# Attention, routed and shared experts, and a lookup-table feed-forward layer

A Trainium2 kernel in raw Bass, and a series of changes to it. Each change is traced through the code, then its result is given.

The kernel runs 1024 tokens, in four batches of 256, through a normalised attention stage, a shared expert with eight routed experts, a second attention stage and a feed-forward layer whose weights are decoded from a table. Each engine has its own in-order program, and semaphores such as `qk_sb`, `sc_mm` and `xn_ok` carry every dependency between engines. Eight PSUM banks (`hb`, `yb`, `tb`, `rb`) are reused by successive stages under names such as `sc_banks`, `lt_banks` and `ct_banks`. The experts run as units of nine steps: `first` writes the ring `hb`, and `second` trails it by two steps and accumulates in `yb`. ScalarE and the vector engine empty the banks into SBUF, while GpSimd computes inverse deviations, splits weights, and gathers and scatters rows.

## The inputs

The reference program's inputs, by name, type and shape:

~~~text
x: float32 [4, 256, 256]
ctx_512: float32 [4, 256, 64]
mask_SxS2_bk1: bool [256, 256]
mask_BxS2_bf0: bool [4, 256]
L0_xattn_W_k: float32 [64, 64]
L0_xattn_b_k: float32 [64]
L0_xattn_ln_gamma: float32 [256]
L0_xattn_ln_beta: float32 [256]
L0_ffn_gate_w: float32 [256, 8]
L0_ffn_w1: float32 [8, 256, 1024]
L0_ffn_b1: float32 [8, 1024]
L0_ffn_w2: float32 [8, 1024, 256]
L0_ffn_b2: float32 [8, 256]
L0_ffn_wd: float32 [8, 256, 32]
L0_ffn_wu: float32 [8, 32, 256]
L0_ffn_sw1: float32 [256, 1024]
L0_ffn_sb1: float32 [1024]
L0_ffn_sw2: float32 [1024, 256]
L0_ffn_sb2: float32 [256]
L0_ffn_swd: float32 [256, 32]
L0_ffn_swu: float32 [32, 256]
L1_xattn_Wq: float32 [64, 64]
L1_xattn_bq: float32 [64]
L1_xattn_Wk: float32 [64, 64]
L1_xattn_bk: float32 [64]
L1_ffn_lut: float32 [16]
L1_ffn_gate_idx: int32 [688, 256]
L1_ffn_up_idx: int32 [688, 256]
L1_ffn_down_idx: int32 [256, 688]
~~~

## The kernel

This version passes the check below. Parts that the changes do not touch are left out, as marked.

~~~python
from contextlib import ExitStack
import concourse.bass as bass
from concourse import mybir
F32 = mybir.dt.float32
F32R = mybir.dt.float32r
BF16 = mybir.dt.bfloat16
I32 = mybir.dt.int32
U32 = mybir.dt.uint32
U8 = mybir.dt.uint8
ALU = mybir.AluOpType
ACT = mybir.ActivationFunctionType
AX = mybir.AxisListType
P = 128
B, S, D = 4, 256, 256
NTOK = B * S
T = NTOK // P
HT = T // 2
DK = D // P
H = 64
E, TOPK, RANK = 8, 2, 32
HID = 1024
CAP = int(NTOK * 1.25 / E)
SLOTS = TOPK * CAP
NF = HID // P
STEPS = NF + 1
UNITS = E + 2
UTOK = NTOK // 2
AHEAD = 6
LAG = 2
RING = 3
INTER, LUTN = 688, 16
NG = -(-INTER // P)
LASTG = INTER - (NG - 1) * P
FULL = INTER - LASTG
GATE0, UP0, BOTH0, DOWN0 = 0, DK * FULL, 2 * DK * FULL, 2 * DK * FULL + DK * P
GRING, GLAG = 4, 3
LUTW = DOWN0 + NG * D
JOBS = E
JW = LUTW // JOBS
JOPS = 21
BIG = 1.0e6
LOWEST = -3.4028235e38
CONSTS = 10
NCH = -(-SLOTS // P)
HT2 = T // 2 * TOPK
MAPW = E * NCH
def program(nc, t):
    ctx = ExitStack()
    with ctx:
        def sb(name, shape, dt=F32):
            return ctx.enter_context(nc.sbuf_tensor(name, shape, dt))
        def sem(name):
            return ctx.enter_context(nc.semaphore(name))
        ident = sb("ident", [P, P])
# ... lines 55 to 68 left out
        qk_form = sb("qk_form", [H + 1, H + 1])
        gamma = sb("gamma", [P, S])
        beta = sb("beta", [P, S])
        gate_w = sb("gate_w", [P, DK, E])
# ... lines 73 to 156 left out
        hb = [ctx.enter_context(nc.psum_tensor(f"hb{i}", [P, 512], F32)) for i in range(RING)]
        yb = [ctx.enter_context(nc.psum_tensor(f"yb{i}", [P, 512], F32)) for i in range(2)]
        tb = [ctx.enter_context(nc.psum_tensor(f"tb{i}", [P, 512], F32)) for i in range(2)]
        rb = ctx.enter_context(nc.psum_tensor("rb", [P, 512], F32))
        down_banks = (rb, yb[0])
        ffn_banks = (hb[0], hb[1], hb[2], yb[1])
        sc_banks = (hb[1], yb[0], hb[2], yb[1])
        lt_banks = (rb, tb[0])
        ct_banks = (rb, tb[1])
        parts = [bank[:, 0:HT * E].rearrange("p (t e) -> p t e", e=E) for bank in ct_banks]
        counts = [bank[:, P:P + HT * TOPK * E] for bank in ct_banks]
        maps = [bank[:, S:S + 2 * MAPW] for bank in ct_banks]
        third_map = tb[1][:, S + P:S + P + 2 * E]
        x3n_ok = sem("x3n_ok")
        x_in = [sem(f"x_in{b}") for b in range(B)]
        ctx_in = sem("ctx_in")
        qk_in = sem("qk_in")
        ln_in = sem("ln_in")
        gate_in = sem("gate_in")
        mask_in = sem("mask_in")
        lut_in = sem("lut_in")
        bias_in = sem("bias_in")
        raw1_in = [sem(f"raw1_in{q}") for q in range(3)]
        raw2_in = [[sem(f"raw2_in{p}_{q}") for q in range(3)] for p in range(2)]
        idx_in = sem("idx_in")
        xg_in = [sem(f"xg_in{q}") for q in range(2)]
        spare_zero = sem("spare_zero")
        xn_kept = sem("xn_kept")
        y_out = [sem(f"y_out{q}") for q in range(2)]
        x_kept = sem("x_kept")
        x_back = [sem(f"x_back{b}") for b in range(B)]
# ... lines 188 to 201 left out
        kv_mm = sem("kv_mm")
        kv_sb = sem("kv_sb")
        p_ok = sem("p_ok")
        pT_mm = sem("pT_mm")
# ... lines 206 to 267 left out
        def third(pack, src, q):
            return pack[src, :, q * 3 * D:(q + 1) * 3 * D].rearrange("p (s n) -> p s n", n=D)
        def blocks_of(shared):
            return UTOK // P if shared else SLOTS // P
        def hidden(s, shared, turn):
            if shared:
                at = turn * NF * SLOTS + s % RING * UTOK
                return h32[:, at:at + UTOK]
            at = (turn * NF + s) * SLOTS
            return h32[:, at:at + SLOTS]
        def product(r):
            return h32[:, r * 2 * S:r * 2 * S + S]
        def gate_of(r):
            return h32[:, r * 2 * S + S:(r + 1) * 2 * S]
        def u_is(u, n):
            return isinstance(u, int) and u == n
        def exp_rows(which, b):
            if which == 0 or b < 2:
                return sm[:, b % 2, :, :]
            return xg[:, b - 2, 0:2, 0:S]
        def squares_to(b):
            return sm[:, b, :, :] if b < 2 else scores[:, 2 * b:2 * b + 2, :]
        def columns_of(shared):
            return UTOK if shared else SLOTS
        @block.sync
        def _(sp):
# ... lines 294 to 299 left out
            sp.dma_start(proj_qk[:, :, :], t["projqk"]).then_inc(qk_in, 16)
            sp.dma_start(gamma[:, :], t["gamma"]).then_inc(ln_in, 16)
            sp.dma_start(beta[:, :], t["beta"]).then_inc(ln_in, 16)
            sp.dma_start(gate_w[:, :, :], t["gate_w"].rearrange("(k p) e -> p k e", p=P)).then_inc(gate_in, 16)
            for q in range(3):
# ... lines 305 to 328 left out
            def keep_rows(half):
                ts = slice(HT * half, HT * half + HT)
                rows = t["xnorm"][UTOK * half:UTOK * half + UTOK, :]
                sp.wait_ge(xn_ok, HT * half + HT)
                sp.dma_start(rows.rearrange("(i p) d -> p i d", p=P), xn[:, ts, :]).then_inc(xn_kept, 16)
            def keep_x(half):
                ts = slice(HT * half, HT * half + HT)
                rows = t["xacc"][UTOK * half:UTOK * half + UTOK, :]
                sp.dma_start(rows.rearrange("(i p) d -> p i d", p=P), x[:, ts, :]).then_inc(x_kept, 16)
# ... lines 338 to 344 left out
            def load_codes(job):
                sp.wait_ge(lk, job * JOPS - JOPS + 4)
                at = slice(job * JW, job * JW + JW) if isinstance(job, int) else bass.ds(job * JW, JW)
                sp.dma_start(idx32[:, :], t["idx"][:, at]).then_inc(idx_in, 16)
# ... lines 349 to 366 left out
        def _(gp):
# ... lines 368 to 375 left out
            def powers(stage, b):
                ts = slice(2 * b, 2 * b + 2)
                done["vare"] += 1
                gp.wait_ge(vare_ok, done["vare"])
                gp.tensor_tensor(rstd[:, stage, ts], vare[:, stage, ts], minus_half[:, :], ALU.pow)\
                    .then_inc(rstd_ok[stage], 1)
            def inv_std(stage, b, eps):
                ts = slice(2 * b, 2 * b + 2)
                gp.wait_ge(mv_ok[stage], 2 * b + 2)
                gp.tensor_scalar(vare[:, stage, ts], mv[:, stage, ts, 1], eps, None, ALU.add).then_inc(vare_ok, 1)
                powers(stage, b)
            def inv_sim(b):
                ts = slice(2 * b, 2 * b + 2)
                gp.wait_ge(ssq_ok, 2 * b + 2)
                gp.tensor_scalar(vare[:, 1, ts], ssq[:, ts], 1.0 / S, S * 1e-6 * S * S, ALU.mult, ALU.add)\
                    .then_inc(vare_ok, 1)
                powers(1, b)
            gp.memset(ones[:, :], 1.0).then_inc(consts_ok, 1)
            def count_up(dst, step, n, base=0, lane=0):
                gp.iota(dst, pattern=[[step, n]], base=base, channel_multiplier=lane,
                        allow_small_or_imprecise_dtypes=True).then_inc(consts_ok, 1)
# ... lines 397 to 405 left out
            gp.affine_select(out=before[:, :], in_=before[:, :], compare_op=ALU.is_gt, fill=0.0,
                             base=0, pattern=[[1, P]], channel_multiplier=-1).then_inc(consts_ok, 1)
            inv_std(0, 0, 1e-5)
            gp.wait_ge(consts_ok, CONSTS)
            gp.wait_ge(zero_ok, 1)
# ... lines 411 to 421 left out
            gp.memset(low_third[H + RANK:H + RANK + 1, :, :], 1.0).then_inc(ones_row, 1)
            gp.wait_ge(ones_row, 6)
            inv_std(0, 1, 1e-5)
            def split_lo(j, slot):
                gp.wait_ge(w_hi_ok, j + 1)
                gp.tensor_tensor(w_lo[:, slot, :], raw1[:, slot, :], w_hi[:, slot, :].bitcast(F32), ALU.subtract)\
                    .then_inc(w_lo_ok, 1)
            inv_std(0, 2, 1e-5)
            inv_std(0, 3, 1e-5)
            for b in range(3):
                inv_sim(b)
            inv_std(2, 0, 1e-5)
            inv_sim(3)
            inv_std(2, 1, 1e-5)
            gp.wait_ge(xn_ok, HT)
            for j in range(AHEAD):
                split_lo(j, j)
            inv_std(2, 2, 1e-5)
            inv_std(2, 3, 1e-5)
            def gather(u, turn):
                if u == 1:
                    gp.wait_ge(row_ok, 1)
                    gp.wait_ge(xn_kept, 32)
                    gp.wait_ge(spare_zero, 32)
                if u > 2:
                    gp.wait_ge(xT_mm, u)
                for c in range(3):
                    n = min(P, SLOTS - c * P)
                    gp.indirect_dma_start(xg[0:n, turn, c, :], None, t["xnorm"],
                                          bass.IndirectOffsetOnAxis(ap=row_of[0:n, u - 1, c:c + 1], axis=0))\
                        .then_inc(xg_in[turn], 16)
            acc_third = t["xacc"].rearrange("r (h d) -> (r h) d", d=P)
            def scatter_y(u, turn):
                if u_is(u, 1):
                    gp.wait_ge(third_row_ok, 1)
                else:
                    gp.wait_ge(y_out[0], u * 32 - 32)
                    gp.wait_ge(y_out[1], u * 16 - 16)
                gp.wait_ge(y_read, u * 3 - 1)
                gp.wait_ge(x_kept, 32)
                for c in range(2):
                    gp.indirect_dma_start(t["xacc"], bass.IndirectOffsetOnAxis(ap=row_of[:, u - 1, c:c + 1], axis=0),
                                          ysb[:, c, :], None, compute_op=ALU.add).then_inc(y_out[0], 16)
                gp.wait_ge(y_read, u * 3)
                gp.indirect_dma_start(acc_third, bass.IndirectOffsetOnAxis(ap=third_row[:, u - 1:u], axis=0),
                                      ysb[:, 2, 0:P], None, compute_op=ALU.add).then_inc(y_out[1], 16)
            gather(1, 1)
            gather(2, 0)
# ... lines 470 to 492 left out
        def _(pe):
            def keep_busy(n, bank):
                for _ in range(n):
                    pe.matmul(bank[:, S:2 * S], idle_rows[:, 0:P], idle_rows[:, :], start=True, stop=True)
# ... lines 497 to 499 left out
            def values(half):
                for j in range(HT * half, HT * half + HT):
                    mm = pe.matmul((hb[2], rb)[half][:, j * H:(j + 1) * H],
                                   ctxT[:, j * P:(j + 1) * P], projw[:, :], start=True, stop=True)
                mm.then_inc(kv_mm, 1)
            def project(n):
                pe.wait_ge(ctxc_ok, 2 * n + 2)
                pe.matmul(hb[2 * n][0:H, :], projw[0:H, :], ctxc[:, n * 512:(n + 1) * 512], start=True, stop=True)\
                    .then_inc(kvT_mm, 1)
# ... lines 509 to 519 left out
            def mix(b):
                pe.wait_ge(pT_sb, b + 1)
                pe.wait_ge(kv_sb, b // 2 + 1)
                if b >= 2:
                    pe.wait_ge(outT_sb, b - 1)
# ... lines 525 to 528 left out
            def similar(b):
                pe.wait_ge(outT_sb, b + 1)
                pe.wait_ge(kvT_sb, 1 if b < 2 else 2)
                if b == RING:
                    pe.wait_ge(sm_in, 2)
# ... lines 534 to 537 left out
            values(0)
            keep_busy(5, yb[1])
            project(0)
            transpose_p(0)
# ... lines 542 to 548 left out
            pe.wait_ge(qk_in, 16)
            pe.wait_ge(kv_sb, 2)
            pe.matmul(rb[0:H + 1, 0:H + 1], proj_qk[:, 0, :], proj_qk[:, 1, :], start=True, stop=True)\
                .then_inc(form_mm, 1)
            project(1)
            mix(2)
            transpose_p(3)
            similar(2)
            mix(3)
            similar(3)
            pe.wait_ge(pT_sb, B)
            pe.wait_ge(outT_sb, B)
            pe.wait_ge(form_sb, 1)
            for n in range(2):
                pe.matmul(tb[n][0:H + 1, :], qk_form[:, :], ctxT[:, n * 512:(n + 1) * 512],
                          start=True, stop=True).then_inc(qk_mm, 1)
            def score(b):
                if b == 0:
                    pe.wait_ge(sm_in, 4)
                elif b == 2:
                    pe.wait_ge(sm_in, 6)
                pe.wait_ge(qk_sb, b // 2 + 1)
                for i in range(2):
                    mm = pe.matmul(sc_banks[b][:, i * S:(i + 1) * S], qkT[:, b * S + i * P:b * S + (i + 1) * P],
                                   ctxT[:, b * S:(b + 1) * S], start=True, stop=True)
                mm.then_inc(sc_mm, 1)
            def transpose_rows(rows, blocks, width):
                for k in range(DK):
                    for c in range(blocks):
                        n = min(P, width - c * P)
                        mm = pe.transpose(tb[k][:, c * P:c * P + n], rows(c)[0:n, k * P:(k + 1) * P],
                                          ident[0:n, 0:n])
                mm.then_inc(xT_mm, 1)
            def token_rows(half):
                pe.wait_ge(xn_ok, HT * half + HT)
                if half:
                    pe.wait_ge(xT_lo_ok, 1)
                transpose_rows(lambda c: xn[:, HT * half + c, :], HT, UTOK)
            def logits_of(half):
                pe.wait_ge(xT_lo_ok, half + 1)
                for n in range(2 * DK):
                    k, a = n % DK, (xT_hi, xT_lo)[n // DK]
                    mm = pe.matmul(lt_banks[half][:, :], gate_parts[:, k, :], a[:, half, k, :],
                                   start=(n == 0), stop=(n == 3))
                mm.then_inc(logitsT_mm, 1)
            def logits_rows(half):
                pe.wait_ge(logitsT_sb, half + 1)
                pe.wait_ge(both_ok, 1)
                for j in range(HT):
                    at = (HT * half + j) * P
                    mm = pe.matmul(ct_banks[half][:, j * E:(j + 1) * E], logitsT[:, at:at + P], both_parts[:, :],
                                   start=True, stop=True)
                mm.then_inc(logits_mm, 1)
            def count(half):
# ... lines 603 to 608 left out
                for j in range(last + 1):
                    to = max(j + 1 - t0, 0)
                    src = onehot[:, j, :, :].rearrange("p k e -> p (k e)").unsqueeze(1)
                    mm = pe.matmul(counts[half][:, to * w:], ones[:, :], src.broadcast_to([P, HT - to, w]),
                                   start=False, stop=(j == last), skip_group_check=True)
                mm.then_inc(counts_mm, 1)
            def slot_map(half):
                pe.wait_ge(map_in_ok, half + 1)
                for n in range(HT2):
                    mm = pe.matmul(maps[half], lane_oh[half][:, n, :], map_in[half][:, n, :, :].rearrange("p v m -> p (v m)"),
                                   start=(n == 0), stop=(n == HT2 - 1))
                mm.then_inc(map_mm, 1)
            def third_rows():
                pe.wait_ge(map_read, 2)
                last = map_sum.rearrange("p (n c) -> p n c", c=NCH)[:, :, NCH - 1]
                for half in range(2):
                    mm = pe.matmul(third_map[half * H:(half + 1) * H, :], ident[:, 0:H], last, start=True, stop=True)
                mm.then_inc(third_map_mm, 1)
            score(0)
            score(1)
            pe.wait_ge(qk_sb, 2)
            pe.wait_ge(kv_sb, 2)
            pe.wait_ge(consts_ok, CONSTS)
            pe.wait_ge(xn_ok, 2)
            keep_busy(3, rb)
            token_rows(0)
            score(2)
            score(3)
            pe.wait_ge(gate_ok, 2)
            logits_of(0)
            pe.wait_ge(sm_in, 2 * B)
            def first(g, u, s, shared, turn):
                pe.wait_ge(w_lo_ok, g + 1)
                if u_is(u, 0) and s in (1, 2):
                    pe.wait_ge(sc_sb, 2 * s - 1)
                if s > RING:
                    pe.wait_ge(h32_ok, u * NF + s - RING)
                elif s == RING:
                    if shared:
                        pe.wait_ge(low32_ok, u + 1)
                    else:
                        pe.wait_ge(low_third_ok, u)
                elif not u_is(u, 0):
                    pe.wait_ge(h32_ok, u * NF + s - RING + 1)
                n = columns_of(shared)
                terms = [(w, a, k) for k in range(DK) for w, a in ((w_hi, xT_hi), (w_lo, xT_hi), (w_hi, xT_lo))]
                for i, (w, a, k) in enumerate(terms):
                    mm = pe.matmul(hb[s % RING][:, 0:n], w[:, s, k * P:(k + 1) * P], a[:, turn, k, 0:n],
                                   start=(i == 0), stop=(i == len(terms) - 1))
                mm.then_inc(mm1, 1)
            def second(u, s, shared, turn, loads=None, blocks=None):
                if loads is not None and s % 3 == 0:
                    pe.wait_ge(raw2_in[turn][s // 3], loads)
                if s > 0:
                    pe.wait_ge(h32_ok, u * NF + s)
                else:
                    pe.wait_ge(up_ok, u + 1)
                    pe.wait_ge(low_ok, u + 1)
                for c in blocks or range(blocks_of(shared)):
                    rows = slice(c * P, (c + 1) * P)
                    if s > 0:
                        h, w = hidden(s - 1, shared, turn)[:, rows], raw2[:, turn, s, :]
                    else:
                        h, w = lowrank[:, rows], w_up[:, :]
                    mm = pe.matmul(yb[c // 2][:, (c % 2) * D:(c % 2 + 1) * D], h, w,
# ... lines 674 to 676 left out
            def third_block(u, turn):
# ... lines 678 to 683 left out
                for s in range(STEPS):
                    for half in range(2):
                        mm = pe.matmul(yb[1][half * H:(half + 1) * H, 0:P],
                                       hidden(s - 1, False, turn)[:, rows] if s > 0 else low_third[:, turn, :],
                                       raw2[:, turn, s, half * P:(half + 1) * P],
                                       start=(s == 0), stop=(s == STEPS - 1), skip_group_check=True)
                mm.then_inc(third_mm, 1)
            def unit(u, turn, shared=False, after_shared=False, rows=None):
                pe.wait_ge(xT_lo_ok, u + 2 if not shared or u else 1)
                loads = (u - turn) * 8 + 16
                for s in range(STEPS):
                    g = u * STEPS + s
                    first(g, u, s, shared, turn)
                    if u_is(u, 0):
                        if s == 3:
                            count(0)
# ... lines 700 to 702 left out
                        elif s == 5:
                            logits_of(1)
                        elif s == 6:
                            count(1)
                        elif s == 7:
                            slot_map(1)
                        elif s == 8:
                            third_rows()
                    if s == LAG + 1:
                        if after_shared:
                            pe.wait_ge(shared_read, 2)
                        elif u_is(u, 0):
                            pe.wait_ge(sc_sb, B)
                        elif shared:
                            pe.wait_ge(y_read, u * 3 - 3)
                        else:
                            pe.wait_ge(y_read, u * 3 - 4)
                        second(u, 0, shared, turn, loads)
                    if s == 4 and u_is(u, 0):
                        second(u, s - LAG, shared, turn, loads, range(2, 4))
                    elif s > LAG:
                        second(u, s - LAG, shared, turn, loads)
                    elif s < LAG and (not isinstance(u, int) or u > 1):
                        second(u - 1, STEPS + s - LAG, after_shared, 1 - turn)
                        if s == LAG - 1 and not after_shared:
                            third_block(u - 1, 1 - turn)
                    if rows is not None and s == 5:
                        rows(u + 1, 1 - turn)
                    if u_is(u, 0):
                        if s == 0:
                            logits_rows(0)
                        elif s == 5:
                            logits_rows(1)
                        elif s == 6:
                            slot_map(0)
            def expert_rows(u, turn):
                pe.wait_ge(xT_lo_ok, u + 1)
                if u_is(u, 1):
                    pe.wait_ge(third_row_ok, 1)
                if isinstance(u, int):
                    pe.wait_ge(xg_in[turn], 48 * ((u + 1) // 2))
                else:
                    pe.wait_ge(xg_in[turn], (u + turn) * 24)
                transpose_rows(lambda c: xg[:, turn, c, :], 3, SLOTS)
            def shared_rows(u, turn):
                pe.wait_ge(xT_lo_ok, u + 1)
                transpose_rows(lambda c: xn[:, 4 + c, :], 4, UTOK)
            pe.wait_ge(ones_row, 6)
# ... lines 751 to 760 left out
            def transpose_x3(b):
                pe.wait_ge(x3n_ok, 2 * b + 2)
                if b < 2:
                    pe.wait_ge(xT_lo_ok, E + 3)
                else:
                    pe.wait_ge(x3T_lo, b - 1)
                for i in range(2):
# ... lines 768 to 791 left out
            def down(b, f):
# ... lines 793 to 798 left out
                K = P if f < NG - 1 else LASTG
# ... lines 800 to 811 left out
            for n in range(B * NG + GLAG):
                if n < B * NG:
                    gate_up(n // NG, n % NG)
                if n >= GLAG:
                    down((n - GLAG) // NG, (n - GLAG) % NG)
                if n % NG == 4 and n // NG + 1 < B:
                    transpose_x3(n // NG + 1)
        @block.scalar
        def _(act):
            def copy(dst, src, scale=1.0):
                return act.activation(dst, src, ACT.Copy, scale=scale)
            def pT_copy(b):
                act.wait_ge(pT_mm, b + 1)
                if b >= 2:
                    act.wait_ge(outT_mm, b - 1)
                copy(pT[:, b % 2, :, :], tb[b % 2][:, :].rearrange("p (k s) -> p k s", k=2)).then_inc(pT_sb, 1)
            def outT_copy(b):
                act.wait_ge(outT_mm, b + 1)
                if b >= 2:
                    act.wait_ge(sim_mm, b - 1)
                copy(outT[:, b % 2, :], yb[b % 2][0:H, 0:S]).then_inc(outT_sb, 1)
            def exps(which, b):
                for i in range(2):
                    tile = 2 * b + i
                    act.wait_ge(nmx_ok, 2 * (which * B + b) + i + 1)
                    row = exp_rows(which, b)[:, i, :]
                    act.activation(row, row, ACT.Exp, bias=nmx[:, which, tile:tile + 1],
                                   scale=rstd[:, 3, tile:tile + 1] if which else 1.0, accum_out=esum[:, which, tile:tile + 1]).then_inc(exp_ok, 1)
            def split_hi(j, slot, u):
                act.wait_ge(raw1_in[slot // 3], u * 16 + 16)
                if not isinstance(j, int) or j >= STEPS:
                    act.wait_ge(mm1, j - STEPS + 1)
                copy(w_hi[:, slot, :], raw1[:, slot, :]).then_inc(w_hi_ok, 1)
            def squares(b):
                act.wait_ge(sim_mm, b + 1)
                for i in range(2):
                    tile = 2 * b + i
                    act.activation(squares_to(b)[:, i, :], hb[b % RING][:, i * S:(i + 1) * S], ACT.Square,
                                   accum_out=ssq[:, tile:tile + 1]).then_inc(ssq_ok, 1)
            def values_copy(half):
                act.wait_ge(kv_mm, half + 1)
                tiles = slice(HT * half, HT * half + HT)
                copy(kv[:, tiles, :], (hb[2], rb)[half][:, :].rearrange("p (t h) -> p t h", h=H)[:, tiles, :])\
                    .then_inc(kv_sb, 1)
            def kvT_copy(n):
                act.wait_ge(kvT_mm, n + 1)
                copy(kvT[:, n * 512:(n + 1) * 512], hb[2 * n][0:H, :]).then_inc(kvT_sb, 1)
            values_copy(0)
            kvT_copy(0)
            pT_copy(0)
            values_copy(1)
            outT_copy(0)
            pT_copy(1)
            squares(0)
            outT_copy(1)
            pT_copy(2)
            squares(1)
            act.wait_ge(form_mm, 1)
            copy(qk_form[:, :], rb[0:H + 1, 0:H + 1]).then_inc(form_sb, 1)
            kvT_copy(1)
            outT_copy(2)
            pT_copy(3)
            exps(0, 0)
            outT_copy(3)
            squares(2)
            exps(0, 1)
            split_hi(0, 0, 0)
            squares(3)
            def score_copy(b):
                act.wait_ge(sc_mm, b + 1)
                copy(scores[:, 2 * b:2 * b + 2, :], sc_banks[b][:, :].rearrange("p (i s) -> p i s", i=2),
                     scale=float(H) ** -0.5).then_inc(sc_sb, 1)
            def rows_hi(count, turn, width):
                act.wait_ge(xT_mm, count)
                for k in range(DK):
                    copy(xT_hi[:, turn, k, 0:width], tb[k][:, 0:width]).then_inc(xT_hi_ok, 1)
            def logits_copy(half):
                act.wait_ge(logitsT_mm, half + 1)
                copy(logitsT[:, half * UTOK:(half + 1) * UTOK], lt_banks[half][0:2 * E, :]).then_inc(logitsT_sb, 1)
            def logits_exp(half):
                ts = slice(HT * half, HT * half + HT)
                act.wait_ge(ldiff_ok, half + 1)
                act.activation(lexp[:, ts, :], ldiff[:, ts, :], ACT.Exp).then_inc(lexp_ok, 1)
            for n in range(2):
                act.wait_ge(qk_mm, n + 1)
                copy(qkT[:, n * 512:(n + 1) * 512], tb[n][0:H + 1, :]).then_inc(qk_sb, 1)
            act.wait_ge(gate_in, 16)
            act.wait_ge(consts_ok, CONSTS)
            copy(gate_parts[:, :, 0:E], gate_w[:, :, :]).then_inc(gate_ok, 1)
            split_hi(1, 1, 0)
            score_copy(0)
            split_hi(2, 2, 0)
            score_copy(1)
            rows_hi(1, 0, UTOK)
            exps(0, 2)
            score_copy(2)
            score_copy(3)
            act.wait_ge(raw2_in[0][0], 16)
            copy(w_up[:, :], raw2[:, 0, 0, :]).then_inc(up_hi_ok, 1)
            logits_copy(0)
            for j in range(3, 5):
# ... lines 913 to 941 left out
            def up_hi(u, turn):
                act.wait_ge(raw2_in[turn][0], (u - turn) * 8 + 16)
                if not u_is(u, 0):
                    act.wait_ge(mm2, u * STEPS - STEPS + 1)
                copy(w_up[:, :], raw2[:, turn, 0, :]).then_inc(up_hi_ok, 1)
            def read_y(u, g, turn):
                act.wait_ge(mm2, g)
# ... lines 949 to 951 left out
                for c in range(2):
                    copy(ysb[:, c, :], yb[0][:, c * D:(c + 1) * D], scale=wsel[:, turn, c:c + 1]).then_inc(y_read, 1)
                act.wait_ge(third_mm, u)
                if not isinstance(u, int) or u > 1:
                    act.wait_ge(y_out[1], u * 16 - 16)
                copy(ysb[:, 2, 0:P], yb[1][:, 0:P], scale=wsel[:, turn, 2:3]).then_inc(y_read, 1)
            def unit(u, turn, shared=False, after_shared=False, width=0):
                for s in range(STEPS):
# ... lines 960 to 989 left out
            def x3T_copy(b):
                act.wait_ge(x3T_mm, b + 1)
                if b >= 2:
                    act.wait_ge(gu_mm, (b - 1) * NG)
                copy(xT_hi[:, b % 2, :, 0:S], tb[b % 2][:, :].rearrange("p (k s) -> p k s", k=DK)).then_inc(x3T_hi, 1)
            x3T_copy(0)
            for n in range(B * NG):
# ... lines 997 to 1010 left out
        def _(dve):
# ... lines 1012 to 1014 left out
            def stats(stage, tile, src):
                dve.bn_stats(bst[:, tile, :], src).then_inc(bst_ok, 1)
                n_bst["n"] += 1
                dve.wait_ge(bst_ok, n_bst["n"])
                dve.bn_aggr(mv[:, stage, tile, :], bst[:, tile, :]).then_inc(mv_ok[stage], 1)
            def normalise(stage, tile, dst, src, done):
                dve.tensor_scalar(dst, src, mv[:, stage, tile, 0:1], rstd[:, stage, tile:tile + 1],
                                  ALU.subtract, ALU.mult).then_inc(done, 1)
            def own(ins):
                ins.then_inc(sm_step, 1)
                n_sm["n"] += 1
                dve.wait_ge(sm_step, n_sm["n"])
            lut_i = lut[:, :].bitcast(I32)
            low_byte = idx32[:, :].bitcast(U8).rearrange("p (n b) -> p n b", b=4)[:, :, 0]
            def lookup(job, slot):
                A, Q, C, U = (pick[:, i, :] for i in range(4))
                m1, m2, m3 = (bits[:, i, :] for i in range(3))
                at = slice(job * JW, job * JW + JW)
                def mask(m, n):
                    dve.tensor_scalar(m, low_byte, 1 << n, None, ALU.bitwise_and).then_inc(lk, 1)
                def pair(dst, n):
                    dve.tensor_scalar(dst, bit0[:, :], lut_x[:, n:n + 1], lut_i[:, 2 * n:2 * n + 1], ALU.bitwise_and,
                                      ALU.bitwise_xor).then_inc(lk, 1)
                def keep_or(dst, m, src):
                    dve.copy_predicated(dst, m, src).then_inc(lk, 1)
                def done(n):
                    dve.wait_ge(lk, job * JOPS + n)
# ... lines 1042 to 1096 left out
            def first_stats(b):
                dve.wait_ge(x_in[b], 16)
                for tile in (2 * b, 2 * b + 1):
                    stats(0, tile, x[:, tile, :])
            def first_norm(b):
                dve.wait_ge(rstd_ok[0], b + 1)
                for tile in (2 * b, 2 * b + 1):
                    normalise(0, tile, xn[:, tile, 0:D], x[:, tile, :], p_ok)
            def centre(b):
                cols = slice(b * S, (b + 1) * S)
                if b == 0:
                    dve.wait_ge(ctx_in, 32)
                own(dve.tensor_reduce(ctx_sum[:, b:b + 1], ctxT[0:H, cols], AX.X, ALU.add))
                dve.tensor_scalar(ctxc[:, cols], ctxT[0:H, cols], float(S), ctx_sum[:, b:b + 1], ALU.mult, ALU.subtract)\
                    .then_inc(ctxc_ok, 1)
            first_stats(0)
            centre(0)
            centre(1)
            first_norm(0)
            first_stats(1)
            centre(2)
            centre(3)
            first_norm(1)
            first_stats(2)
            first_stats(3)
            first_norm(2)
            first_norm(3)
            dve.wait_ge(ln_in, 32)
            dve.wait_ge(ident_ok, 1)
            dve.tensor_tensor(both_parts[:, :], ident[0:2 * E, 0:E], ident[0:2 * E, E:2 * E], ALU.add).then_inc(both_ok, 1)
            def sim_rows(b):
                dve.wait_ge(rstd_ok[1], b + 1)
                for i in range(2):
                    tile = 2 * b + i
                    dve.scalar_tensor_tensor(out=exp_rows(0, b)[:, i, :], in0=hb[b % RING][:, i * S:(i + 1) * S],
                                             scalar=rstd[:, 1, tile:tile + 1], in1=gamma[:, :],
                                             op0=ALU.mult, op1=ALU.mult).then_inc(sm_in, 1)
                for i in range(2):
                    col = slice(2 * b + i, 2 * b + i + 1)
                    row = exp_rows(0, b)[:, i, :]
                    dve.wait_ge(sm_in, 2 * b + i + 1)
                    own(dve.tensor_tensor_reduce(row, row, beta[:, :], 1.0, LOWEST, ALU.add, ALU.max, mx[:, 0, col]))
                    dve.tensor_scalar(nmx[:, 0, col], mx[:, 0, col], -1.0, 0.0, ALU.mult, ALU.add).then_inc(nmx_ok, 1)
            def add_probs(which, b, stage, rows=(0, 1)):
                ts = slice(2 * b, 2 * b + 2)
                dve.wait_ge(exp_ok, 2 * (which * B + b) + 2)
                if rows[0] == 0:
                    own(dve.reciprocal(rsum[:, which, ts], esum[:, which, ts]))
                for i in rows:
                    tile = 2 * b + i
                    own(dve.scalar_tensor_tensor(out=x[:, tile, :], in0=exp_rows(which, b)[:, i, :],
                                                 scalar=rsum[:, which, tile:tile + 1], in1=x[:, tile, :],
                                                 op0=ALU.mult, op1=ALU.add))
                    stats(stage, tile, x[:, tile, :])
            def norm_x(stage, b, done):
                dve.wait_ge(rstd_ok[stage], b + 1)
                for tile in (2 * b, 2 * b + 1):
                    normalise(stage, tile, xn[:, tile, 0:D], x[:, tile, :], done)
            def rows_lo(count, turn, width):
                for k in range(DK):
                    dve.wait_ge(xT_hi_ok, (count - 1) * DK + k + 1)
                    ins = dve.tensor_tensor(xT_lo[:, turn, k, 0:width], tb[k][:, 0:width],
                                            xT_hi[:, turn, k, 0:width].bitcast(F32), ALU.subtract)
                ins.then_inc(xT_lo_ok, 1)
            dve.wait_ge(lut_in, 16)
            own(dve.tensor_tensor(lut_x[:, :], lut_i[:, 0:LUTN:2], lut_i[:, 1:LUTN:2], ALU.bitwise_xor))
            sim_rows(0)
            sim_rows(1)
# ... lines 1165 to 1175 left out
            def rts(ins):
                ins.then_inc(rt, 1)
                n_rt["n"] += 1
            def rt_wait():
                dve.wait_ge(rt, n_rt["n"])
# ... lines 1181 to 1227 left out
            def map_rows(half):
# ... lines 1229 to 1252 left out
                for v in range(2):
                    ins = dve.tensor_tensor(map_in[half][:, :, v, :].rearrange("p n (e m) -> p n e m", m=NCH),
                                            onehot[:, ts, :, :].rearrange("p t k e -> p (t k) e").unsqueeze(3)
                                            .broadcast_to(full),
                                            in_chunk[:, v, :, :].unsqueeze(2).broadcast_to(full), ALU.mult)
                    rts(ins) if v == 0 else ins.then_inc(map_in_ok, 1)
            def map_half():
                dve.wait_ge(map_mm, 1)
# ... lines 1261 to 1265 left out
            def map_done():
                dve.wait_ge(map_mm, 2)
                dve.wait_ge(map_read, 1)
                dve.tensor_tensor(row_of[:, :, :], map_f[:, 0:MAPW].rearrange("p (e m) -> p e m", m=NCH),
                                  maps[1][:, 0:MAPW].rearrange("p (e m) -> p e m", m=NCH), ALU.add).then_inc(row_ok, 1)
                dve.tensor_tensor(map_sum, map_f, maps[1], ALU.add).then_inc(map_read, 1)
                dve.wait_ge(map_read, 2)
                own(dve.tensor_copy(wmap[:, :, 0:2],
                                    map_sum[:, MAPW:2 * MAPW].rearrange("p (e m) -> p e m", m=NCH)[:, :, 0:2]))
            def third_done():
                dve.wait_ge(third_map_mm, 1)
                dve.tensor_copy(wmap[:, :, 2], third_map[:, E:2 * E]).then_inc(wmap_ok, 1)
                dve.tensor_scalar(third_row[:, :], third_map[:, 0:E], 2.0, third_at[:, 0:1], ALU.mult, ALU.add)\
                    .then_inc(third_row_ok, 1)
# ... lines 1280 to 1286 left out
            def dead_rows():
                own(dve.tensor_scalar(dead[:, :], dead[:, :], 3.0e38, 1.0e10, ALU.mult, ALU.mult))
                own(dve.tensor_tensor(dead[:, :], dead[:, :], dead[:, :], ALU.subtract))
            def up_rows(u, turn):
                if u_is(u, 0):
                    dve.wait_ge(ones_row, 6)
                dve.wait_ge(up_hi_ok, u + 1)
                dve.scalar_tensor_tensor(out=w_up[H:P, :], in0=w_up[H:P, :].bitcast(F32), scalar=up_sign[H:P, 0:1],
                                         in1=raw2[H:P, turn, 0, :], op0=ALU.mult, op1=ALU.add).then_inc(up_ok, 1)
            def weights_of(u, turn):
                if u > 2:
                    dve.wait_ge(y_read, u * 3 - 6)
                dve.wait_ge(wmap_ok, 1)
                dve.tensor_copy(wsel[:, turn, :], wmap[:, u - 1, :]).then_inc(wsel_ok, 1)
# ... lines 1301 to 1319 left out
            def add_shared(half):
                dve.wait_ge(mm2, STEPS if half == 0 else UNITS * STEPS)
                for i in range(2):
                    ts = slice(4 * half + 2 * i, 4 * half + 2 * i + 2)
                    dve.scalar_tensor_tensor(out=x[:, ts, :], in0=yb[i][:, :].rearrange("p (c d) -> p c d", c=2),
                                             scalar=0.2, in1=x[:, ts, :], op0=ALU.mult, op1=ALU.add)\
                        .then_inc(shared_read, 1)
            def combined(b):
                dve.wait_ge(x_back[b], 16)
                for tile in (2 * b, 2 * b + 1):
                    stats(3, tile, x[:, tile, :])
            def attend(b):
# ... lines 1332 to 1343 left out
                dve.wait_ge(rstd_ok[3], b + 1)
                dve.tensor_tensor(nmx[:, 1, ts], mx[:, 1, ts], rstd[:, 3, ts], ALU.mult).then_inc(nmx_ok, 2)
            def weights_lo(u, s):
                j, slot = u * STEPS + s + AHEAD, (s + AHEAD) % STEPS
# ... lines 1348 to 1352 left out
            def low_rows(u, n):
                dve.wait_ge(low_hi_ok, u + 1)
                dve.wait_ge(low32_ok, u + 1)
                dve.tensor_tensor(lowrank[RANK:H, 0:n], low32[RANK:H, 0:n], lowrank[RANK:H, 0:n].bitcast(F32),
                                  ALU.subtract).then_inc(low_ok, 1)
# ... lines 1358 to 1371 left out
            def codes_of(job):
                def extra(s):
                    lookup(job, 2 * s)
                    lookup(job, 2 * s + 1)
                return extra
# ... lines 1377 to 1402 left out
            def x3T_split(b):
                dve.wait_ge(x3T_hi, b + 1)
                dve.tensor_tensor(xT_lo[:, b % 2, :, 0:S], tb[b % 2][:, :].rearrange("p (k s) -> p k s", k=DK),
                                  xT_hi[:, b % 2, :, 0:S].bitcast(F32), ALU.subtract).then_inc(x3T_lo, 1)
            def finish(b):
                dve.wait_ge(down_mm, (b + 1) * NG)
                ts = slice(2 * b, 2 * b + 2)
                dve.tensor_tensor(x[:, ts, :], x[:, ts, :], down_banks[b % 2][:, :].rearrange("p (c d) -> p c d", c=2),
                                  ALU.add).then_inc(x4_ok, 1)
            x3T_split(0)
            for later in range(2, B):
                dve.wait_ge(x_back[later], 16)
            add_shared(1)
            for n in range(B * NG):
# ... lines 1417 to 1421 left out
                K = P if f < NG - 1 else LASTG
                up = ffn_banks[r][0:K, S:2 * S] if f < NG - 1 else ffn_banks[r][0:K, 0:S]
                dve.tensor_tensor(h_hi[0:K, r, 0:S], gate_of(r)[0:K, :], up, ALU.mult)
                dve.tensor_tensor(product(r)[0:K, :], gate_of(r)[0:K, :], up, ALU.mult).then_inc(prod_ok, 1)
                if f == 4 and b + 1 < B:
                    x3T_split(b + 1)
# ... lines 1428 to 1451 left out
def kernel(**inputs):
# ... lines 1453 to 1455 left out
    def arr(name):
        return np.ascontiguousarray(inputs[name])
    def lanes(a, n=P):
        return np.ascontiguousarray(np.broadcast_to(a, (n, *a.shape)))
    def stream(w1, w2, wd, wu, b2):
        first = w1.reshape(DK, P, NF, P).transpose(1, 2, 0, 3).reshape(P, NF, DK * P)
        second = w2.reshape(NF, P, D).transpose(1, 0, 2)
        low = np.concatenate([wd] * (P // RANK), axis=1).reshape(DK, P, P).transpose(1, 0, 2).reshape(P, 1, DK * P)
        up = np.concatenate([wu] * 3 + [b2[None, :]] * 2 + [np.zeros((P - 3 * RANK - 2, D), w1.dtype)])[:, None, :]
        return (np.concatenate([low, first], axis=1).reshape(P, STEPS * D),
                np.concatenate([up, second], axis=1).reshape(P, STEPS * D))
# ... lines 1467 to 1493 left out
    tensors = {n[:-5]: nc.dram_tensor(n, a.shape, mybir.dt.from_np(a.dtype), kind="ExternalInput").ap()
               for n, a in arrays.items()}
    tensors["xnorm"] = nc.dram_tensor("xnorm_dram", (NTOK + SLOTS, D), F32).ap()
    tensors["xacc"] = nc.dram_tensor("xacc_dram", (NTOK + SLOTS, D), F32).ap()
    tensors["out"] = nc.dram_tensor("out_dram", (B, S, D), F32, kind="ExternalOutput").ap()
# ... lines 1499 to 1501 left out
~~~

## The check

Each version is built for the chip and then run in the instruction-level simulator with its race detector on. The run must end, and the outputs must be finite and agree with the reference within bounds. A version can fail by a data race (a PSUM bank conflict among them), a semaphore race, a deadlock, NaN or inf, wrong values, a read of memory that it has not written, or a refusal by the build. The simulator fills memory that was never written with NaN and refuses most reads of bytes that still belong to an earlier tile.

## Change 1, to the kernel above

This one passes the check and is taken as given; some later changes start from it.

~~~diff
--- before.py
+++ after.py
@@ -39,7 +39,7 @@
 JW = LUTW // JOBS
 JOPS = 21
 BIG = 1.0e6
-LOWEST = -3.4028235e38
+LOWEST, HIGHEST = -3.4028235e38, 3.4028235e38
 CONSTS = 10
 NCH = -(-SLOTS // P)
 HT2 = T // 2 * TOPK
@@ -172,6 +172,7 @@
         ctx_in = sem("ctx_in")
         qk_in = sem("qk_in")
         ln_in = sem("ln_in")
+        minus_ln = sem("minus_ln")
         gate_in = sem("gate_in")
         mask_in = sem("mask_in")
         lut_in = sem("lut_in")
@@ -431,8 +432,8 @@
             for b in range(3):
                 inv_sim(b)
             inv_std(2, 0, 1e-5)
+            inv_std(2, 1, 1e-5)
             inv_sim(3)
-            inv_std(2, 1, 1e-5)
             gp.wait_ge(xn_ok, HT)
             for j in range(AHEAD):
                 split_lo(j, j)
@@ -562,16 +563,17 @@
             for n in range(2):
                 pe.matmul(tb[n][0:H + 1, :], qk_form[:, :], ctxT[:, n * 512:(n + 1) * 512],
                           start=True, stop=True).then_inc(qk_mm, 1)
-            def score(b):
+            def score(b, tiles=(0, 1)):
                 if b == 0:
                     pe.wait_ge(sm_in, 4)
                 elif b == 2:
                     pe.wait_ge(sm_in, 6)
                 pe.wait_ge(qk_sb, b // 2 + 1)
-                for i in range(2):
+                for i in tiles:
                     mm = pe.matmul(sc_banks[b][:, i * S:(i + 1) * S], qkT[:, b * S + i * P:b * S + (i + 1) * P],
                                    ctxT[:, b * S:(b + 1) * S], start=True, stop=True)
-                mm.then_inc(sc_mm, 1)
+                if i == 1:
+                    mm.then_inc(sc_mm, 1)
             def transpose_rows(rows, blocks, width):
                 for k in range(DK):
                     for c in range(blocks):
@@ -836,7 +838,7 @@
                     act.wait_ge(nmx_ok, 2 * (which * B + b) + i + 1)
                     row = exp_rows(which, b)[:, i, :]
                     act.activation(row, row, ACT.Exp, bias=nmx[:, which, tile:tile + 1],
-                                   scale=rstd[:, 3, tile:tile + 1] if which else 1.0, accum_out=esum[:, which, tile:tile + 1]).then_inc(exp_ok, 1)
+                                   scale=rstd[:, 3, tile:tile + 1] if which else -1.0, accum_out=esum[:, which, tile:tile + 1]).then_inc(exp_ok, 1)
             def split_hi(j, slot, u):
                 act.wait_ge(raw1_in[slot // 3], u * 16 + 16)
                 if not isinstance(j, int) or j >= STEPS:
@@ -861,6 +863,9 @@
             pT_copy(0)
             values_copy(1)
             outT_copy(0)
+            act.wait_ge(ln_in, 32)
+            for row in (gamma, beta):
+                copy(row[:, :], row[:, :], scale=-1.0).then_inc(minus_ln, 1)
             pT_copy(1)
             squares(0)
             outT_copy(1)
@@ -869,14 +874,14 @@
             act.wait_ge(form_mm, 1)
             copy(qk_form[:, :], rb[0:H + 1, 0:H + 1]).then_inc(form_sb, 1)
             kvT_copy(1)
+            exps(0, 0)
             outT_copy(2)
             pT_copy(3)
-            exps(0, 0)
+            exps(0, 1)
             outT_copy(3)
             squares(2)
-            exps(0, 1)
+            squares(3)
             split_hi(0, 0, 0)
-            squares(3)
             def score_copy(b):
                 act.wait_ge(sc_mm, b + 1)
                 copy(scores[:, 2 * b:2 * b + 2, :], sc_banks[b][:, :].rearrange("p (i s) -> p i s", i=2),
@@ -1121,7 +1126,7 @@
             first_stats(3)
             first_norm(2)
             first_norm(3)
-            dve.wait_ge(ln_in, 32)
+            dve.wait_ge(minus_ln, 2)
             dve.wait_ge(ident_ok, 1)
             dve.tensor_tensor(both_parts[:, :], ident[0:2 * E, 0:E], ident[0:2 * E, E:2 * E], ALU.add).then_inc(both_ok, 1)
             def sim_rows(b):
@@ -1135,8 +1140,8 @@
                     col = slice(2 * b + i, 2 * b + i + 1)
                     row = exp_rows(0, b)[:, i, :]
                     dve.wait_ge(sm_in, 2 * b + i + 1)
-                    own(dve.tensor_tensor_reduce(row, row, beta[:, :], 1.0, LOWEST, ALU.add, ALU.max, mx[:, 0, col]))
-                    dve.tensor_scalar(nmx[:, 0, col], mx[:, 0, col], -1.0, 0.0, ALU.mult, ALU.add).then_inc(nmx_ok, 1)
+                    dve.tensor_tensor_reduce(row, row, beta[:, :], 1.0, HIGHEST, ALU.add, ALU.min, nmx[:, 0, col])\
+                        .then_inc(nmx_ok, 1)
             def add_probs(which, b, stage, rows=(0, 1)):
                 ts = slice(2 * b, 2 * b + 2)
                 dve.wait_ge(exp_ok, 2 * (which * B + b) + 2)
~~~

## Change 2, on top of change 1

~~~diff
--- before.py
+++ after.py
@@ -627,13 +627,10 @@
                     mm = pe.matmul(third_map[half * H:(half + 1) * H, :], ident[:, 0:H], last, start=True, stop=True)
                 mm.then_inc(third_map_mm, 1)
             score(0)
-            score(1)
-            pe.wait_ge(qk_sb, 2)
-            pe.wait_ge(kv_sb, 2)
+            score(1, (0,))
             pe.wait_ge(consts_ok, CONSTS)
-            pe.wait_ge(xn_ok, 2)
-            keep_busy(3, rb)
             token_rows(0)
+            score(1, (1,))
             score(2)
             score(3)
             pe.wait_ge(gate_ok, 2)
~~~

The change splits `score(1)` into two halves around `token_rows(0)` and removes `keep_busy(3, rb)` together with the waits on `qk_sb`, `kv_sb` and `xn_ok` that stood before it. Two things are to be checked: whether `score_copy(1)` and `token_rows(0)` can each proceed without a circular wait, and whether the transposes write `tb[1]` only after the second `qkT` copy has read it.

`score_copy(1)` waits for `sc_mm` 2, which now comes from `score(1, (1,))`, behind `token_rows(0)`. `token_rows(0)` waits for `xn_ok` 4, which rests on `rstd_ok[2]`, `mv_ok[2]` and `exp_ok` 4, and so on `exps(0, 0)` and `exps(0, 1)`. ScalarE queues both ahead of `score_copy(1)`. The next item behind it, `rows_hi(1, 0, UTOK)`, already waited for `token_rows(0)`. No circle closes.

`transpose_rows` writes `tb[0]` for `k` 0 and `tb[1]` for `k` 1. Both banks were last filled by the `qk_form` matmuls and are read by ScalarE's two copies into `qkT`, each adding one to `qk_sb`. `score(0)` and `score(1, (0,))` both wait for `b // 2 + 1`, which is 1, so they cover only the copy out of `tb[0]`. `consts_ok` counts GpSimd's constants, and `exps(0, 1)` stands ahead of both copies on ScalarE.

With `pe.wait_ge(qk_sb, 2)` gone, nothing orders the second copy before the transposes into `tb[1]`. The Trainium skill's page "PSUM — Partial Sum Buffer" states that two engines in one bank and quadrant collide without arbitration.

Verdict: it fails with a data race.

Result: the version failed with a data race.

~~~text
PsumBankConflict: PSUM bank conflict (core 0): PE WRITE(tb1) and the earlier Activation READ(tb1) both use PSUM bank 6, partitions 0-31, and nothing orders them: the earlier instruction is Activation instruction #30 and engine PE is only synchronized with Activation instructions through #29. Two engines may not access one 2048-byte PSUM bank within the same 32-partition quadrant at the same time, reads included and whether or not their bytes overlap (here partitions 0-64 on Activation and 0-127 on PE): the bank is one single-ported RAM per partition and the hardware does not arbitrate. On trn2 the NEFF runs to completion and NRT reports TRAINIUM_NC_ERROR_TYPE_PSUM_COLLISION (NRT_EXEC_COMPLETED_WITH_ERR, code 1004), a colliding read can return corrupted data and a colliding Activation or DVE write is mostly dropped; measured for every pairing of a PE write, an Activation read or write and a DVE read or write in one block, clean across quadrants and across banks. Order the two with a semaphore wait, or put them on different banks. (neuron-cc's scheduler fences such pairs, in a pass concourse does not run; Tile serializes the accesses to each PSUM bank.)
[cut]
~~~

## Change 3, to the kernel above

~~~diff
--- before.py
+++ after.py
@@ -712,7 +712,7 @@
                         if after_shared:
                             pe.wait_ge(shared_read, 2)
                         elif u_is(u, 0):
-                            pe.wait_ge(sc_sb, B)
+                            pe.wait_ge(sc_sb, 3)
                         elif shared:
                             pe.wait_ge(y_read, u * 3 - 3)
                         else:
@@ -735,6 +735,8 @@
                             logits_rows(1)
                         elif s == 6:
                             slot_map(0)
+                        elif s == 7:
+                            score(3)
             def expert_rows(u, turn):
                 pe.wait_ge(xT_lo_ok, u + 1)
                 if u_is(u, 1):
~~~

The change lowers the `sc_sb` wait before unit 0's first `second` call from `B` to 3 and adds a `score(3)` call at `s == 7` of that unit. Two things are to be checked: whether `second` writes `yb[1]` only after `score_copy(3)` has read it, and whether the call at `s == 7` leaves the partial sums accumulating in `yb[1]` intact.

`score_copy(3)` gives the fourth `sc_sb`, so a wait for 3 does not cover it. `second` at step 0 also waits for `up_ok` 1. `up_rows` raises that after `up_hi_ok` 1, which comes from ScalarE's `copy(w_up[:, :], raw2[:, 0, 0, :])`, queued behind `score_copy(3)`. ScalarE's queue is strict FIFO, so `yb[1]` has been read before `second` writes it.

Unit 0 has `UTOK // P` = 4 blocks, and `yb[c // 2]` puts blocks 2 and 3 in the two 256-column halves of `yb[1]`. At `s == 7`, `second` issues step 5, and the added `score(3)` follows. `sc_banks[3]` is `yb[1]`; its two matmuls cover all 512 columns with `start=True`, which by the Trainium skill's page "PSUM — Partial Sum Buffer" overwrites the data.

The sums of steps 0 to 5 are replaced by scores of batch 3, with steps 6 to 8 still to come. `add_shared(0)` waits for `mm2` 9, takes `yb[1]` times 0.2 and adds it to tiles 2 and 3 of `x`. Both writers are TensorE on the same row tile, so no race arises; the values of batch 1 are wrong.

Verdict: it gives wrong values.

Result: the version gave wrong values.

~~~text
output 0 (4, 256, 256): relative error 3.926e+01 (under 2e-2 is asked for); farthest at (1, 163, 14): -592.1085815429688 for -1.0051305294036865
~~~

## Change 4, on top of change 1

~~~diff
--- before.py
+++ after.py
@@ -563,17 +563,16 @@
             for n in range(2):
                 pe.matmul(tb[n][0:H + 1, :], qk_form[:, :], ctxT[:, n * 512:(n + 1) * 512],
                           start=True, stop=True).then_inc(qk_mm, 1)
-            def score(b, tiles=(0, 1)):
+            def score(b):
                 if b == 0:
                     pe.wait_ge(sm_in, 4)
                 elif b == 2:
                     pe.wait_ge(sm_in, 6)
                 pe.wait_ge(qk_sb, b // 2 + 1)
-                for i in tiles:
+                for i in range(2):
                     mm = pe.matmul(sc_banks[b][:, i * S:(i + 1) * S], qkT[:, b * S + i * P:b * S + (i + 1) * P],
                                    ctxT[:, b * S:(b + 1) * S], start=True, stop=True)
-                if i == 1:
-                    mm.then_inc(sc_mm, 1)
+                mm.then_inc(sc_mm, 1)
             def transpose_rows(rows, blocks, width):
                 for k in range(DK):
                     for c in range(blocks):
@@ -634,15 +633,15 @@
             pe.wait_ge(xn_ok, 2)
             keep_busy(3, rb)
             token_rows(0)
+            score(1)
             score(2)
-            score(3)
             pe.wait_ge(gate_ok, 2)
             logits_of(0)
             pe.wait_ge(sm_in, 2 * B)
             def first(g, u, s, shared, turn):
                 pe.wait_ge(w_lo_ok, g + 1)
-                if u_is(u, 0) and s in (1, 2):
-                    pe.wait_ge(sc_sb, 2 * s - 1)
+                if u_is(u, 0) and s == 1:
+                    pe.wait_ge(sc_sb, 1)
                 if s > RING:
                     pe.wait_ge(h32_ok, u * NF + s - RING)
                 elif s == RING:
@@ -714,7 +713,7 @@
                         if after_shared:
                             pe.wait_ge(shared_read, 2)
                         elif u_is(u, 0):
-                            pe.wait_ge(sc_sb, B)
+                            pe.wait_ge(sc_sb, 3)
                         elif shared:
                             pe.wait_ge(y_read, u * 3 - 3)
                         else:
~~~

The change removes the `tiles` argument of `score`, adds a `score(1)` call behind `token_rows(0)`, drops the `score(3)` call there, and reduces the `sc_sb` waits in `first` and `unit`. Two things are to be checked: whether `first` at `s == 2` writes `hb[2]` only after `score_copy(2)` has read it, and whether `sc_mm` reaches the count that `score_copy(3)` awaits.

`score(2)` writes `sc_banks[2]`, which is `hb[2]`, and `first` at `s == 2` writes the same bank, now without an `sc_sb` wait. At `s == 0`, though, unit 0 calls `logits_rows(0)`, which waits for `logitsT_sb` 1 from `logits_copy(0)`. ScalarE's strict FIFO queue has that copy behind `score_copy(2)`, so this place holds.

The diff adds a `score(1)` behind `token_rows(0)`, but the `score(1)` right after `score(0)` lies outside its hunks and stays. The calls are `score(0)`, `score(1)`, `score(1)`, `score(2)`, so `sc_mm` reaches the 4 that `score_copy(3)` awaits, although no score was written to `yb[1]`.

The repeated call decides. `score_copy(1)` waits for `sc_mm` 2, met by the first `score(1)`, and reads `yb[0]`. The second call writes both halves of `yb[0]` and waits only for `qk_sb` 1. The `xn_ok` 4 in `token_rows(0)` rests on `exps(0, 1)`, ahead of `score_copy(1)` on ScalarE. Neither access waits for the other, so both can be in that bank at once. `score_copy(2)` is released one call early too, but stands later in the queue.

Verdict: it fails with a data race.

Result: the version failed with a data race.

~~~text
PsumBankConflict: PSUM bank conflict (core 0): Activation READ(yb0) and the earlier PE WRITE(yb0) both use PSUM bank 3, partitions 0-31, and nothing orders them: the earlier instruction is PE instruction #87 and engine Activation is only synchronized with PE instructions through #74. Two engines may not access one 2048-byte PSUM bank within the same 32-partition quadrant at the same time, reads included and whether or not their bytes overlap (here partitions 0-127 on PE and 0-127 on Activation): the bank is one single-ported RAM per partition and the hardware does not arbitrate. On trn2 the NEFF runs to completion and NRT reports TRAINIUM_NC_ERROR_TYPE_PSUM_COLLISION (NRT_EXEC_COMPLETED_WITH_ERR, code 1004), a colliding read can return corrupted data and a colliding Activation or DVE write is mostly dropped; measured for every pairing of a PE write, an Activation read or write and a DVE read or write in one block, clean across quadrants and across banks. Order the two with a semaphore wait, or put them on different banks. (neuron-cc's scheduler fences such pairs, in a pass concourse does not run; Tile serializes the accesses to each PSUM bank.)
[cut]
~~~
